# More source-block groups per destination, retuned overflow and edge capacities, and a new PSUM bank assignment in the layer phase

A Trainium2 kernel in raw Bass, reviewed for correctness before it was run.

## The reference

~~~python
import numpy as np
import jax
import jax.numpy as jnp
def _softmax(x, axis=-1):
    return jax.nn.softmax(x, axis=axis)
def _gelu(x):
    return jax.nn.gelu(x, approximate=True)
def _silu(x):
    return jax.nn.silu(x)
def _sigmoid(x):
    return jax.nn.sigmoid(x)
def _layernorm(x, axis=-1, eps=1e-05):
    m = jnp.mean(x, axis=axis, keepdims=True)
    v = jnp.var(x, axis=axis, keepdims=True)
    return (x - m) / jnp.sqrt(v + eps)
def _scatter_add(tgt, idx, src, axis=0):
    return tgt.at[idx].add(src)
def _segment_sum(src, seg, n):
    return jax.ops.segment_sum(src, seg, n)
kernel_name = 'mk_gnn_preln_d1_gnn_r16_8da1f6'
def setup_inputs(seed: int=0):
    np.random.seed(seed)
    _w = jnp.asarray
    def _rec_inputs():
        import jax
        import jax.numpy as jnp
        _gk = jax.random.key(seed)
        x = -0.000202 + 1 * jax.random.normal(jax.random.fold_in(_gk, 1), (6250, 64), jnp.float32)
        _s = jax.random.randint(jax.random.fold_in(_gk, 2), (100000,), 0, 6250, jnp.int32)
        _d = jax.random.randint(jax.random.fold_in(_gk, 3), (100000,), 0, 6250, jnp.int32)
        _loop = jnp.arange(6250, dtype=jnp.int32)
        src = jnp.concatenate([_s, _d, _loop])
        dst = jnp.concatenate([_d, _s, _loop])
        _o = jnp.argsort(dst, stable=True)
        src = src[_o]
        dst = dst[_o]
        edge_attr_64 = -5.16925e-05 + 1.00005 * jax.random.normal(jax.random.fold_in(_gk, 11), (206250, 64), jnp.float32)
        return (x, src, dst, edge_attr_64)
    x, src, dst, edge_attr_64 = _rec_inputs()
    def _L0_gnn_setup():
        import jax, jax.numpy as jnp
        import numpy as np
        N = 6250
        E = 100000
        C = 64
        H = 64
        L = 4
        EPS_MSG = 1e-07
        LN_EPS = 1e-05
        def _layernorm(x, g, b):
            mu = jnp.mean(x, axis=-1, keepdims=True)
            var = jnp.mean(jnp.square(x - mu), axis=-1, keepdims=True)
            return (x - mu) * jax.lax.rsqrt(var + LN_EPS) * g + b
        def _genconv(h, edge_attr, src, dst, w1, b1, g1, bb1, w2, b2, t):
            msg = jax.nn.relu(h[src] + edge_attr) + EPS_MSG
            m = msg * t
            seg_max = jax.lax.stop_gradient(jax.ops.segment_max(m, dst, num_segments=N))
            ex = jnp.exp(m - seg_max[dst])
            denom = jax.ops.segment_sum(ex, dst, num_segments=N)
            alpha = ex / (denom[dst] + 1e-16)
            agg = jax.ops.segment_sum(msg * alpha, dst, num_segments=N)
            out = h + agg
            z = jax.nn.relu(_layernorm(out @ w1 + b1, g1, bb1))
            return z @ w2 + b2
        key = jax.random.key(seed)
        ks = jax.random.split(key, 16)
        s = 0.05
        return {'x': jax.random.normal(ks[0], (N, C), jnp.float32), 'edge_index': jax.random.randint(ks[1], (2, E), 0, N, jnp.int32), 'edge_attr': jax.random.normal(ks[2], (E, C), jnp.float32), 'enc_node_w': jax.random.normal(ks[3], (C, H), jnp.float32) * s, 'enc_node_b': jnp.zeros((H,), jnp.float32), 'enc_edge_w': jax.random.normal(ks[4], (C, H), jnp.float32) * s, 'enc_edge_b': jnp.zeros((H,), jnp.float32), 'ln_g': jnp.ones((L, H), jnp.float32), 'ln_b': jnp.zeros((L, H), jnp.float32), 'mlp1_w': jax.random.normal(ks[5], (L, H, 2 * H), jnp.float32) * s, 'mlp1_b': jnp.zeros((L, 2 * H), jnp.float32), 'mlp_ln_g': jnp.ones((L, 2 * H), jnp.float32), 'mlp_ln_b': jnp.zeros((L, 2 * H), jnp.float32), 'mlp2_w': jax.random.normal(ks[6], (L, 2 * H, H), jnp.float32) * s, 'mlp2_b': jnp.zeros((L, H), jnp.float32), 't': jnp.ones((L,), jnp.float32)}
    _L0_gnn_all = _L0_gnn_setup()
    _L0_gnn_in = {k: v for k, v in _L0_gnn_all.items() if k in ('enc_node_w', 'enc_node_b', 'enc_edge_w', 'enc_edge_b', 'ln_g', 'ln_b', 'mlp1_w', 'mlp1_b', 'mlp_ln_g', 'mlp_ln_b', 'mlp2_w', 'mlp2_b', 't')}
    del _L0_gnn_all
    return {'x': x, 'src': src, 'dst': dst, 'edge_attr_64': edge_attr_64, 'L0_gnn_enc_node_w': _L0_gnn_in['enc_node_w'], 'L0_gnn_enc_node_b': _L0_gnn_in['enc_node_b'], 'L0_gnn_enc_edge_w': _L0_gnn_in['enc_edge_w'], 'L0_gnn_enc_edge_b': _L0_gnn_in['enc_edge_b'], 'L0_gnn_ln_g': _L0_gnn_in['ln_g'], 'L0_gnn_ln_b': _L0_gnn_in['ln_b'], 'L0_gnn_mlp1_w': _L0_gnn_in['mlp1_w'], 'L0_gnn_mlp1_b': _L0_gnn_in['mlp1_b'], 'L0_gnn_mlp_ln_g': _L0_gnn_in['mlp_ln_g'], 'L0_gnn_mlp_ln_b': _L0_gnn_in['mlp_ln_b'], 'L0_gnn_mlp2_w': _L0_gnn_in['mlp2_w'], 'L0_gnn_mlp2_b': _L0_gnn_in['mlp2_b'], 'L0_gnn_t': _L0_gnn_in['t']}
def reference(x, src, dst, edge_attr_64, L0_gnn_enc_node_w, L0_gnn_enc_node_b, L0_gnn_enc_edge_w, L0_gnn_enc_edge_b, L0_gnn_ln_g, L0_gnn_ln_b, L0_gnn_mlp1_w, L0_gnn_mlp1_b, L0_gnn_mlp_ln_g, L0_gnn_mlp_ln_b, L0_gnn_mlp2_w, L0_gnn_mlp2_b, L0_gnn_t):
    import jax
    import jax.numpy as jnp
    def _L0_gnn_ref(x, edge_index, edge_attr, enc_node_w, enc_node_b, enc_edge_w, enc_edge_b, ln_g, ln_b, mlp1_w, mlp1_b, mlp_ln_g, mlp_ln_b, mlp2_w, mlp2_b, t):
        import jax, jax.numpy as jnp
        import numpy as np
        N = 6250
        E = 100000
        C = 64
        H = 64
        L = 4
        EPS_MSG = 1e-07
        LN_EPS = 1e-05
        def _layernorm(x, g, b):
            mu = jnp.mean(x, axis=-1, keepdims=True)
            var = jnp.mean(jnp.square(x - mu), axis=-1, keepdims=True)
            return (x - mu) * jax.lax.rsqrt(var + LN_EPS) * g + b
        def _genconv(h, edge_attr, src, dst, w1, b1, g1, bb1, w2, b2, t):
            msg = jax.nn.relu(h[src] + edge_attr) + EPS_MSG
            m = msg * t
            seg_max = jax.lax.stop_gradient(jax.ops.segment_max(m, dst, num_segments=N))
            ex = jnp.exp(m - seg_max[dst])
            denom = jax.ops.segment_sum(ex, dst, num_segments=N)
            alpha = ex / (denom[dst] + 1e-16)
            agg = jax.ops.segment_sum(msg * alpha, dst, num_segments=N)
            out = h + agg
            z = jax.nn.relu(_layernorm(out @ w1 + b1, g1, bb1))
            return z @ w2 + b2
        src, dst = (edge_index[0], edge_index[1])
        h = x @ enc_node_w + enc_node_b
        e = edge_attr @ enc_edge_w + enc_edge_b
        h = _genconv(h, e, src, dst, mlp1_w[0], mlp1_b[0], mlp_ln_g[0], mlp_ln_b[0], mlp2_w[0], mlp2_b[0], t[0])
        for i in range(1, L):
            z = jax.nn.relu(_layernorm(h, ln_g[i], ln_b[i]))
            h = h + _genconv(z, e, src, dst, mlp1_w[i], mlp1_b[i], mlp_ln_g[i], mlp_ln_b[i], mlp2_w[i], mlp2_b[i], t[i])
        return jax.nn.relu(_layernorm(h, ln_g[0], ln_b[0]))
    edge_index = jnp.stack([src, dst])
    h = jnp.maximum(_layernorm(x, axis=-1), 0.0)
    x = x + _L0_gnn_ref(h, edge_index, edge_attr_64, L0_gnn_enc_node_w, L0_gnn_enc_node_b, L0_gnn_enc_edge_w, L0_gnn_enc_edge_b, L0_gnn_ln_g, L0_gnn_ln_b, L0_gnn_mlp1_w, L0_gnn_mlp1_b, L0_gnn_mlp_ln_g, L0_gnn_mlp_ln_b, L0_gnn_mlp2_w, L0_gnn_mlp2_b, L0_gnn_t)
    return x
_drawn_inputs = setup_inputs
def setup_inputs(seed=0):
    import zlib
    import numpy as np
    out = dict(_drawn_inputs(seed))
    spreads = {'L0_gnn_enc_node_b': (0.0, 0.1),
     'L0_gnn_enc_edge_b': (0.0, 0.1),
     'L0_gnn_ln_g': (1.0, 0.2),
     'L0_gnn_ln_b': (0.0, 0.1),
     'L0_gnn_mlp1_b': (0.0, 0.1),
     'L0_gnn_mlp_ln_g': (1.0, 0.2),
     'L0_gnn_mlp_ln_b': (0.0, 0.1),
     'L0_gnn_mlp2_b': (0.0, 0.1),
     'L0_gnn_t': (1.0, 0.2)}
    factors = {}
    for name, (base, spread) in spreads.items():
        noise = np.random.default_rng([zlib.crc32(name.encode()), seed]).standard_normal(out[name].shape)
        drawn = base * np.exp(spread * noise) if base else spread * noise
        out[name] = jnp.asarray(drawn.astype(out[name].dtype))
    for name, factor in factors.items():
        out[name] = (out[name] * factor).astype(out[name].dtype)
    return out
~~~

## The kernel before

This version passed the check below.

Parts that the change does not touch are left out, as marked.

~~~python
from contextlib import ExitStack
import numpy as np
import concourse.bass as bass
from concourse import mybir
from concourse.alu_op_type import AluOpType as ALU
FP32 = mybir.dt.float32
BF16 = mybir.dt.bfloat16
I32 = mybir.dt.int32
ACT = mybir.ActivationFunctionType
AX = mybir.AxisListType
EPS_MSG = 1e-07
LN_EPS = 1e-05
NEG = -3.0e38
RSQRT_SEED = 0x5F3759DF
OVER = (39, 23, 21, 20, 19, 19, 18, 18, 17, 17, 17, 16, 16, 16, 16, 15, 15, 15, 15, 14, 14, 14, 14,
        13, 13, 13, 13, 12, 12, 12, 12, 12, 11, 11, 11, 11, 10, 10, 10, 10, 9, 9, 9, 9, 8, 8, 7, 7, 6)
EDGES = (64,) + (54,) * 2 + (52,) * 2 + (50,) * 4 + (48,) * 8 + (46,) * 8 + (44,) * 10 + (42,) * 14
SCATTERED = 14
class Shapes:
    def __init__(self, nodes, edges, layers):
        self.N, self.E, self.L = nodes, edges, layers
        self.mid = edges // 2
        self.b_tile = (self.mid - 64) // 128
        self.tiles = (-(-self.mid // 128), -(-edges // 128) - self.b_tile)
        self.blocks = -(-(max(self.tiles) + 1) // 8) * 2
        self.NT = 4 * self.blocks
        self.pairs = -(-(nodes // 2 + 60) // 128)
        self.NP = 128 * self.pairs
        self.ns_hi = nodes // 2 + 40
        self.ns_lo = nodes - self.ns_hi
        self.front = self.NP - self.ns_lo
        assert self.ns_lo >= 128 * (self.pairs - 1) and self.ns_hi + self.NP < nodes + 128
        self.RP = 2 * self.NP + 128
        self.ND = -(-nodes // 128)
        self.NN = 128 * self.ND
        assert self.ND == len(OVER) == len(EDGES) == 2 * self.pairs - 1
        self.singles = 15
        self.groups = [(b, 1) for b in range(self.singles)]
        self.groups += [(b, 2) for b in range(self.singles, self.ND, 2)]
        self.G = len(self.groups)
        self.ones = [sum(n for _, n in self.groups[:s]) for s in range(self.G + 1)]
        assert self.ones[-1] == self.ND and self.G == 32
        self.sorted = [d // 2 if d % 2 else self.ND - 1 - d // 2 for d in range(self.ND)]
        self.place = [self.sorted.index(b) for b in range(self.ND)]
        self.V = [OVER[b] for b in self.sorted]
        self.K = [EDGES[b] for b in self.sorted]
        self.S = [self.G + v for v in self.V]
        self.SP = max(self.S)
        self.voff = [sum(self.V[:d]) for d in range(self.ND + 1)]
        self.units = [(0,)] + [(d, d + 1) for d in range(1, self.ND, 2)]
        self.where = {d: (u, i) for u, ds in enumerate(self.units) for i, d in enumerate(ds)}
        self.RT = self.NN + 1
        self.TC = -(--(-edges // 128) // 127)
        self.CH = 128 * self.TC
        self.NC = -(-edges // 512)
        self.SB = -(-(edges + 64) // 2048)
        self.at = [128 * sum(self.S[:d]) for d in range(self.ND + 1)]
        self.put = self.place[-SCATTERED:]
        rest = self.place[:-SCATTERED]
        self.matched = [(rest[0],)] + list(zip(rest[1::2], rest[2::2]))
        assert SCATTERED % 2 == 0 and len({self.K[d] for d in self.put}) == 1
PACK = {}
_at = 0
for _n, _w in (("w1", 256), ("w2", 64), ("b1", 256), ("b2", 128), ("g", 128),
               ("b", 128), ("g1", 1), ("bb1", 1), ("t", 1), ("flip", 1), ("move", 1)):
    PACK[_n] = (_at, _at + _w)
    _at += _w
PACK_COLS = _at
CONST = {}
_at = 0
for _n, _w in (("ident", 128), ("iota", 128), ("be", 128), ("prow", 2),
               ("base", 32), ("full", 49), ("iota1", 128), ("we", 128), ("wn", 128), ("bn", 128), ("cen", 128),
               ("ms", 2), ("lower", 128), ("shift", 128), ("wrap", 128), ("node", 49),
               ("bins", 64), ("most_v", 49), ("most_k", 49), ("real", 49)):
    CONST[_n] = (_at, _at + _w)
    _at += _w
CONST_COLS = _at
KEEP_COLS = CONST["wn"][0]
class Count:
    def __init__(self, sem):
        self.sem, self.n = sem, 0
    def __call__(self, ins, by=1):
        ins.then_inc(self.sem, by)
        self.n += by
        return self.n
class Landed:
    def __init__(self, sem):
        self.sem, self.n = sem, 0
    def __call__(self, ins):
        ins.then_inc(self.sem, 16)
        self.n += 16
        return self.sem, self.n
def scratch(nc, S, T):
    def dram(name, shape, dt=FP32):
        T[name] = nc.dram_tensor(name, shape, dt, kind="Internal").ap()
    dram("tbl", [2 * S.RP, 64])
    dram("slotd", [128 * S.CH, 1], I32)
    dram("ovd", [128 * S.CH, 1])
    dram("srt", [S.NN, 4])
    dram("zraw", [S.NN, 64])
    dram("ztab", [2 * S.RT, 160])
    dram("enc", [2048 * S.SB, 64])
    dram("ecell", [S.at[-1] + 128 * S.K[S.put[0]], 64])
    dram("ohd", [S.ND, 128, 128 * S.ones[-1]], BF16)
def build(nc, S, T):
    PE, VE, AE, GP, SP = nc.tensor, nc.vector, nc.scalar, nc.gpsimd, nc.sync
    ND, G = S.ND, S.G
    top = ExitStack()
    def sb(name, shape, dt=FP32, ctx=None):
        return (ctx or top).enter_context(nc.sbuf_tensor(name, shape, dt))
    with top:
        sems = [top.enter_context(nc.semaphore(f"m{i}")) for i in range(56)]
        assert [s.num for s in sems] == list(range(sems[0].num, sems[0].num + len(sems)))
        names = iter(sems)
        pe_s, ve_s, ae_s = (next(names) for _ in range(3))
        ld_s = [next(names) for _ in range(8)]
        st_s = [next(names) for _ in range(8)]
# ... lines 118 to 131 left out
        bank = [top.enter_context(nc.psum_tensor(f"bank{i}", [128, 512], FP32)) for i in range(8)]
        keep = sb("keep", [128, KEEP_COLS])
        pack = sb("pack", [128, PACK_COLS])
        kept = {n: keep[:, a:b] for n, (a, b) in CONST.items() if b <= KEEP_COLS}
        ident, iota, be, prow, base, full, iota1, we = (
            kept[n] for n in ("ident", "iota", "be", "prow", "base", "full", "iota1", "we"))
        w1, w2, b1, b2, lng, lnb, g1, bb1, tcol, flip, move = (
            pack[:, a:b] for a, b in PACK.values())
# ... lines 140 to 212 left out
        def encode_edges(P, A, ctx, begin):
# ... lines 214 to 226 left out
            for b in range(S.SB):
# ... lines 228 to 234 left out
                for q in range(8):
                    k = PE.matmul(
                        bank[2 * (b % 2) + q // 4][:, 128 * (q % 4):128 * (q % 4) + 128],
                        ea[:, b % 4, 128 * q:128 * q + 128], we, start=True, stop=True)
                k_enc[b] = P(k)
                AE.wait_ge(pe_s, k_enc[b])
                if b >= 4:
                    awaits(AE, es_at[b - 4])
                for q in (0, 1):
                    k_ev[b] = A(AE.copy(es[:, b % 4, 512 * q:512 * q + 512],
                                        bank[2 * (b % 2) + q][:, :]))
                AE.wait_ge(ae_s, k_ev[b])
                es_at[b] = es_l[b % 4](AE.dma_start(
# ... lines 248 to 251 left out
        def prepare():
            P, V, A = fresh()
            W = S.CH + 128
            with ExitStack() as pc:
# ... lines 256 to 313 left out
                for _ in range(24):
                    PE.matmul(bank[7][:, 0:128], one[:, :], one[:, :], start=True, stop=True)
                awaits(PE, got_c, got_x)
                groups = [(g, min(4, S.pairs - g)) for g in range(0, S.pairs, 4)]
                k_q, k_v, k_p, k_m = {}, {}, {}, {}
                def variances(i):
                    g, n = groups[i]
                    PE.wait_ge(ae_s, k_q[i])
                    for q in range(n):
                        j = g + q
                        k_v[i] = P(PE.matmul(bank[7][:, 2 * j:2 * j + 2],
                                             sq[:, i % 2, 128 * q:128 * q + 128], c["ms"],
                                             start=True, stop=True))
                def encode(i):
# ... lines 328 to 330 left out
                    for j in range(g, g + n):
                        k_p[i] = P(PE.matmul(
                            bank[5 + i % 2][:, 128 * (j - g):128 * (j - g) + 128],
                            xr[:, 128 * j:128 * j + 128], c["wn"], start=True, stop=True))
                for i, (g, n) in enumerate(groups):
                    c0, w = 128 * g, 128 * n
                    if i >= 2:
                        PE.wait_ge(ae_s, k_q[i - 2])
                    k = P(PE.matmul(bank[i % 2][:, 0:w], c["cen"], xt[:, c0:c0 + w],
                                    start=True, stop=True))
                    if i:
                        variances(i - 1)
                    AE.wait_ge(pe_s, k)
                    if i >= 2:
                        AE.wait_ge(pe_s, k_v[i - 2])
                    A(AE.activation(sq[:, i % 2, 0:w], bank[i % 2][:, 0:w], ACT.Square))
                    k_q[i] = A(AE.activation(xr[:, c0:c0 + w], bank[i % 2][:, 0:w], ACT.Relu))
                variances(len(groups) - 1)
                encoding = encode_edges(P, A, pc, lambda: [(ae_s, k_q[len(groups) - 1])])
# ... lines 350 to 393 left out
                vwait(k)
                k = V(VE.tensor_scalar(sh2, sh[:, :], float(S.singles), None, ALU.add))
                vwait(k)
                k = V(VE.tensor_scalar(sh2, sh2, 1, None, ALU.logical_shift_right))
# ... lines 398 to 405 left out
                N = S.CH + 64
# ... lines 407 to 429 left out
                PE.wait_ge(ve_s, k_rp)
                PE.matmul(bank[4][:, 0:ND], c["shift"], nod[:, 2, 0:ND], start=True, stop=False)
                k_sh = P(PE.matmul(bank[4][:, 0:ND], c["wrap"], nod[:, 2, 1:ND + 1],
                                   start=False, stop=True))
                VE.wait_ge(pe_s, k_sh)
                k_re = V(VE.tensor_copy(rend, bank[4][:, 0:ND]))
                k_e = V(VE.tensor_scalar(tmp[:, :], bank[4][:, 0:ND], -1.0, 0.0, ALU.add, ALU.max))
                vwait(k_e)
                k_oi = V(VE.tensor_copy(ni[:, 1, :], tmp[:, :]))
# ... lines 439 to 476 left out
                for d in S.put:
                    c_at = zero_l(SP.dma_start(T["ecell"][S.at[d]:S.at[d + 1], :].rearrange(
                        "(p s) f -> p (s f)", p=128), clr[:, 0:64 * S.S[d]]))
                V(VE.tensor_tensor(nb[:, :], c["bn"], be, ALU.add))
                VE.wait_ge(pe_s, k_v[len(groups) - 1])
                k = V(VE.tensor_scalar(mu[:, 0, :], bank[7][:, 0:n2], LN_EPS, None, ALU.add))
                k = straight(rsqrt_steps(V, mu[:, 0, :], mu[:, 1, :], mu[:, 2, :], mu[:, 3, :],
                                         mui[:, :], k))
                vwait(k)
                for i, (g, n) in enumerate(groups):
                    encode(i)
                    VE.wait_ge(pe_s, k_p[i])
                    k_m[i] = V(VE.tensor_tensor(
                        zs[:, g:g + n, :].rearrange("p j (s f) -> p (j s) f", s=2),
                        bank[5 + i % 2][:, 0:128 * n].rearrange("p (a f) -> p a f", f=64),
                        mu[:, 1, 2 * g:2 * g + 2 * n][:, :, None].broadcast_to([128, 2 * n, 64]),
                        ALU.mult))
                vwait(k_m[len(groups) - 1])
                k_zo = V(VE.tensor_tensor(zo[:, :, :], zs[:, :, :], nb[:, None, :].broadcast_to(
                    [128, S.pairs, 128]), ALU.add))
                k_zz = V(VE.tensor_tensor(zs[:, :, :], zs[:, :, :], c["bn"][:, None, :]
                                          .broadcast_to([128, S.pairs, 128]), ALU.add))
                SP.wait_ge(ve_s, k_zz)
# ... lines 500 to 526 left out
                NB = 64 * ND
                flat = key[:, :, :].rearrange("p a b -> p (a b)")[:, 0:NB]
                ohr = flat.rearrange("p (b d) -> p b d", b=64)
                zero = eq[:, :, :].rearrange("p a b -> p (a b)")[:, 0:NB]
                before = xt[:, 0:NB]
                total, scan = (t.rearrange("p a w -> p (a w)")[:, 0:NB] for t in (
                    ints[:, :, :].bitcast(FP32), floats[:, :, :]))
                k_zero = V(VE.memset(zero, 0.0))
# ... lines 535 to 543 left out
                k_b, k_t = {}, {}
                for i, a in enumerate(range(0, NB, 512)):
                    w = min(512, NB - a)
                    if i >= 2:
                        PE.wait_ge(ae_s, k_b[i - 2])
                        PE.wait_ge(ve_s, k_t[i - 2])
                    PE.matmul(bank[4 + i % 2][:, 0:w], lowb[:, :], flat[:, a:a + w],
                              start=True, stop=True)
                    k = P(PE.matmul(bank[6 + i % 2][:, 0:w], oneb[:, :], flat[:, a:a + w],
                                    start=True, stop=True))
                    AE.wait_ge(pe_s, k)
                    k_b[i] = A(AE.copy(before[:, a:a + w], bank[4 + i % 2][:, 0:w]))
                    VE.wait_ge(pe_s, k)
                    k_t[i] = V(VE.tensor_copy(total[:, a:a + w], bank[6 + i % 2][:, 0:w]))
                vwait(V.n)
                k = V(VE.tensor_tensor_scan(scan, total, zero, 0.0,
# ... lines 560 to 609 left out
                PE.wait_ge(ve_s, k)
                k = P(PE.matmul(bank[4][:, 0:5], one[:, :], bad[:, 0:5], start=True, stop=True))
                VE.wait_ge(pe_s, k)
                k = V(VE.tensor_reduce(tot[:, 0:1], bank[4][:, 0:5], AX.X, ALU.add))
                vwait(k)
                k = V(VE.tensor_scalar(tot[:, 1:2], tot[:, 0:1], 0.0, None, ALU.is_equal))
# ... lines 616 to 648 left out
        def lay(z, npd, wri, dci, outi, ovi, yc):
            P, V, A = fresh()
            units = S.matched
            last = len(units) - 1
            K = [S.K[ds[0]] for ds in units]
            M = [S.S[ds[0]] for ds in units]
            KP, MP = ([len(ds) * v[u] for u, ds in enumerate(units)] for v in (K, M))
            assert max(KP) <= 128 and max(MP) <= 128
            rpi = sb("rpi", [128, ND], I32, yc)
            cmb = sb("cmb", [128, 2, 2, 64], I32, yc)
# ... lines 659 to 663 left out
            WIDE = 102
# ... lines 665 to 672 left out
            cb = sb("cb", [128, 4, 512], BF16, yc)
            oh = sb("oh_lay", [128, 128 * S.ones[-1]], BF16, yc)
            cm_l, ed_l = ([Landed(s) for s in gq_s[a:a + 2]] for a in (4, 8))
            zg_l, oh_l = Landed(gq_s[6]), [Landed(s) for s in st_s[1:4]]
# ... lines 677 to 694 left out
            k_dci = V(VE.tensor_copy(dci[:, :], srt[:, :, 2]))
            V(VE.tensor_tensor(npd[:, :], full, srt[:, :, 1], ALU.subtract))
            V(VE.tensor_scalar(wri[:, :], srt[:, :, 2], float(S.RT + 1), None, ALU.add))
            V(VE.tensor_scalar(outi[:, :], srt[:, :, 2], float(S.front), None, ALU.add))
# ... lines 699 to 709 left out
            n_fill, n_hot, n_four = [0], [0], [0]
            fours = [list(range(a, min(a + 4, S.singles))) for a in range(0, S.singles, 4)]
            fours += [list(range(a, min(a + 4, G))) for a in range(S.singles, G, 4)]
            pieces = [0, S.singles, S.singles + 8]
            def fetch(u):
                for i, d in enumerate(units[u]):
# ... lines 716 to 731 left out
            def fill(work, to, *waits):
                m = n_fill[0]
                n_fill[0] += 1
                if m >= 4:
                    PE.wait_ge(ae_s, k["ev"][m - 4])
                q, src = work(bank[4 + m % 4])
                q = P(q)
                AE.wait_ge(pe_s, q)
                for w in waits:
                    AE.wait_ge(*w)
                k["ev"][m] = A(AE.copy(to, src(bank[4 + m % 4])))
                return q, k["ev"][m]
            def turn_codes(u):
# ... lines 745 to 782 left out
            def spread(u):
# ... lines 784 to 787 left out
                def slots(i):
# ... lines 789 to 793 left out
                    k["hot"][g] = V(VE.tensor_tensor(
                        hot[0:kp, g % 3, 0:n, 0:mp],
                        iota1[0:kp, None, 0:mp].broadcast_to([kp, n, mp]),
                        kct[0:kp, a:a + n][:, :, None].broadcast_to([kp, n, mp]), ALU.is_equal))
                for i in (0, 1):
# ... lines 799 to 849 left out
            def matrices(d, own):
                if n_four[0]:
                    VE.wait_ge(pe_s, k["bc"][n_four[0] - 1])
                k_lc = V(VE.tensor_tensor(lct[:, :], own[:, 0:G], base, ALU.subtract))
                k["split", d] = V(VE.tensor_copy(ovi[:, S.voff[d]:S.voff[d + 1]],
                                                 own[:, G:S.S[d]]))
                then = []
                for four in fours + [None, None]:
                    if four:
# ... lines 859 to 864 left out
                        for j, s in enumerate(four):
                            q = PE.matmul(bank[m % 4][:, 128 * j:128 * j + 128],
                                          lct[:, s:s + 1].broadcast_to([128, 128]),
                                          idb[:, :], start=True, stop=True)
# ... lines 869 to 873 left out
                        wave = cb[:, m % 4, 0:w]
                        k["cast"][m] = A(AE.copy(wave, bank[m % 4][:, 0:w]))
                    if len(then) == 2 or then and not four:
                        compare(d, *then.pop(0))
                    if four:
                        then.append((m, four, wide, wave))
                    yield
            def compare(d, m, four, wide, wave):
                VE.wait_ge(ae_s, k["cast"][m])
                part = max(i for i in range(3) if pieces[i] <= four[0])
                if four[0] == pieces[part] and part in at["oh"]:
                    awaits(VE, at["oh"][part])
                to = oh[:, 128 * S.ones[four[0]]:128 * S.ones[four[-1] + 1]]
                if wide == 1:
                    q = V(VE.tensor_scalar(to, wave, prow[:, 0:1], None, ALU.is_equal))
# ... lines 889 to 895 left out
                if four[-1] + 1 == (pieces + [G])[part + 1]:
                    SP.wait_ge(ve_s, q)
                    a, b = (128 * S.ones[(pieces + [G])[part + i]] for i in (0, 1))
                    at["oh"][part] = oh_l[part](SP.dma_start(T["ohd"][d, :, a:b], oh[:, a:b]))
            def fetch_half(j, h):
# ... lines 901 to 941 left out
            def scattering():
# ... lines 943 to 946 left out
                for j in range(SCATTERED):
                    if j + 1 < SCATTERED:
                        fetch_slots(j + 1)
                    for e in range(KS):
# ... lines 951 to 955 left out
                        at["sc"][j, h] = sc_l[h](GP.indirect_dma_start(
                            T["ecell"], bass.IndirectOffsetOnAxis(ap=ptg[:, j % 2, e:e + 1],
                                                                  axis=0),
                            prows[:, h, a:a + 64], None))
                        if e == 5 and j:
                            fetch_half(j, 1)
                        if e == half + 5 and j + 1 < SCATTERED:
                            fetch_half(j + 1, 0)
                            targets(j + 1)
                        yield
            def put_matrices(j):
# ... lines 967 to 970 left out
                for a in range(0, S.S[d], 20):
# ... lines 972 to 975 left out
                    q = V(VE.tensor_tensor(
                        now, iota1[:, a:a + n][:, :, None].broadcast_to([128, n, KS]),
                        psk[:, r, :][:, None, :].broadcast_to([128, n, KS]), ALU.is_equal))
                    vwait(q)
# ... lines 980 to 1010 left out
            making, share = iter(()), 0.0
            owed, n_put = [0.0], 0
            def make():
                owed[0] += share
                while owed[0] >= 1:
                    owed[0] -= 1
                    next(making, None)
            for u in range(len(units)):
                for _ in spread(u):
                    make()
                scatter(each)
                ahead = iter(())
                if u < last:
                    turn_codes(u + 1)
                    ahead = turn_edges(u + 1)
                for _ in two_to_one(ahead, turn_back(u)):
                    make()
                scatter(each)
                if u + 2 <= last:
                    fetch(u + 2)
                for _ in making:
                    pass
                put = n_put < SCATTERED and n_put in k["ptg"]
                making = chained(*([put_matrices(n_put)] if put else []), unit_matrices(u))
                n_put += put
                per = len(fours) + 2
                share = 1.1 * (len(units[u]) * per + put * (per + 2)) / steps
            for _ in making:
                pass
            for _ in scatters:
                pass
            for j in range(n_put, SCATTERED):
                for _ in put_matrices(j):
                    pass
            awaits(SP, *(at["cell"][u] for u in (last - 1, last)), *at["oh"].values(), at["z"],
                   *(at["sc"][SCATTERED - 1, h] for h in (0, 1)))
            vwait(V.n)
            clear_all()
        def layer(number, tag, args):
            (z, h, npd, wri, dci, outi, ovi, xb, gb, mx, top_x, cm, ds, nt, zb, zr) = args
            final = tag == "last"
            P, V, A = fresh()
            lc = ExitStack()
            with lc:
                n_ep, ep_slots = 3, 24
                n_gp = 4
                ep = sb("ep_" + tag, [128, n_ep, ep_slots, 128], FP32, lc)
                oh = sb("oh_" + tag, [128, 2, 128 * S.ones[-1]], BF16, lc)
                xg = zr if final else None
                gps = bank[0:4]
                both, NA, NB = bank[4:6], bank[6], bank[7]
                pk_l = Landed(pk_s)
                ohl_l = [Landed(s) for s in st_s[2:4]]
                zp_l = Landed(st_s[5])
                ga_l = [Landed(s) for s in gq_s[0:2]]
                zs_l = [Landed(s) for s in gq_s[2:4]]
                xg_l = [Landed(s) for s in gq_s[6:8]]
                xl_l = [Landed(s) for s in gq_s[8:10]]
                k = {n: {} for n in ("add", "pass", "over", "topx", "sub", "exp", "mul", "sums",
                                     "fold", "cm", "node")}
                at = {n: {} for n in ("x", "oh", "g", "xg")}
                def x_of(d, a, b):
                    return xb[d % 2][:, 64 * a:64 * b]
                def slices(d):
                    n = -(-S.S[d] // ep_slots)
                    w = 4 * -(-S.S[d] // (4 * n))
                    return [(a, min(S.S[d], a + w)) for a in range(0, S.S[d], w)]
                ring_of, ring_user = {}, []
                def ring(d, i):
                    if (d, i) not in ring_of:
                        ring_of[d, i] = len(ring_user)
                        ring_user.append((d, i))
                    return ring_of[d, i] % n_ep
                def load_x(d):
                    if d >= 2:
                        SP.wait_ge(ve_s, k["mul"][d - 2])
                    at["x"][d] = xl_l[d % 2](SP.dma_start(
                        x_of(d, 0, S.S[d]), T["ecell"][S.at[d]:S.at[d + 1], :].rearrange(
                            "(p s) f -> p (s f)", p=128)))
                def load_oh(d):
                    if d >= 2:
                        SP.wait_ge(pe_s, k["pass"][d - 2])
                    at["oh"][d] = ohl_l[d % 2](SP.dma_start(
                        oh[:, d % 2, :], T["ohd"][d]))
                def gathers(d):
                    if d >= 2:
                        GP.wait_ge(ve_s, k["over"][d - 2])
                    for v in range(S.V[d]):
                        i = S.voff[d] + v
                        at["g"][d] = ga_l[d % 2](GP.indirect_dma_start(
                            gb[d % 2][:, 64 * v:64 * v + 64], None, T["ztab"],
                            bass.IndirectOffsetOnAxis(ap=ovi[:, i:i + 1], axis=0)))
                def passes(d, j):
                    if j == 0:
                        awaits(PE, at["oh"][d])
                    if (d, j) in before_pass:
                        PE.wait_ge(ve_s, before_pass[d, j])
                    for s in range(8 * j, min(G, 8 * j + 8)):
                        b0, n = S.groups[s]
                        for b in range(b0, b0 + n):
                            at_oh = 128 * (S.ones[s] + b - b0)
                            for part in range(3):
                                q = PE.matmul(
                                    gps[j % n_gp][:, 64 * (s % 8):64 * (s % 8) + 64],
                                    oh[:, d % 2, at_oh:at_oh + 128],
                                    zp[:, b, 64 * part:64 * part + 64],
                                    start=(b == b0 and part == 0),
                                    stop=(b == b0 + n - 1 and part == 2), skip_group_check=True)
                    k["pass"][d] = P(q)
                    k["pass"][d, j] = k["pass"][d]
                before_pass = {}
                def add(d, j):
# ... lines 1123 to 1126 left out
                    x = x_of(d, lo, hi)
                    k["add"][d] = V(VE.tensor_tensor(x, gps[j % n_gp][:, 0:64 * (hi - lo)], x,
                                                     ALU.add))
                    nxt = (d, j + n_gp) if j + n_gp < JS else (d + 1, j % n_gp)
                    before_pass[nxt] = k["add"][d]
                JS = -(-G // 8)
# ... lines 1133 to 1171 left out
                def mul(d, i):
# ... lines 1173 to 1179 left out
                    PE.wait_ge(ve_s, k["mul"][d, i])
                    if i == 0 and d >= 2:
                        PE.wait_ge(ve_s, k["fold"][d - 2])
                    rows = ep[:, r, :, :].rearrange("p s f -> p (s f)")
                    for c in range(a, b, 4):
                        w = 128 * min(4, b - c)
                        q = PE.matmul(both[d % 2][:, 0:w], ident, rows[:, 128 * (c - a):128 * (c - a) + w],
                                      start=(c == 0), stop=(c + 4 >= S.S[d]),
                                      skip_group_check=True)
                    k["sums"][d, i] = P(q)
                def fold(d):
# ... lines 1191 to 1194 left out
                    k["fold"][d] = V(VE.tensor_reduce(
                        ds[:, u % 2, i, :], both[d % 2][:, :].rearrange("p (g c) -> p c g", g=4),
                        AX.X, ALU.add))
                k["node", "den"], k["node", "z"], k["node", "out"] = {}, {}, {}
                zs_at = {}
                def node_unit(u):
                    blocks = S.units[u]
                    D, Q = ds[:, u % 2, :, 0:64], ds[:, u % 2, :, 64:128]
# ... lines 1203 to 1227 left out
                    PE.wait_ge(ve_s, q)
                    q = P(PE.transpose(NB[:, 0:128],
                                       na[:, 0, :, :].rearrange("p s f -> p (s f)"), ident))
                    AE.wait_ge(pe_s, q)
                    q = A(AE.copy(ot[:, :], NB[:, 0:128]))
                    PE.matmul(NA[:, 0:256], ident, b1, start=True, stop=False)
                    yield
                    PE.wait_ge(ae_s, q)
                    q = P(PE.matmul(NA[:, 0:256], ot[:, :], w1, start=False, stop=True))
                    yield "linear1"
                    VE.wait_ge(pe_s, q)
                    q = yield from norm(V, A, NA[:, 0:256].rearrange("p (s c) -> p s c", s=2),
                                        128, hb)
                    yield "normed"
                    PE.wait_ge(ae_s, q)
                    for s in (0, 1):
                        q = P(PE.transpose(NB[:, 128 * s:128 * s + 128], hb[:, s, :], ident))
                    PE.matmul(NA[:, 0:128], ident, b2, start=True, stop=False,
                              skip_group_check=True)
                    yield "turned"
                    AE.wait_ge(pe_s, q)
                    q = A(AE.activation(yt[:, :, :], NB[:, 0:256].rearrange(
                        "p (s c) -> p s c", s=2), ACT.Relu, bias=bb1, scale=g1))
                    PE.wait_ge(ae_s, q)
                    for s in (0, 1):
                        q = P(PE.matmul(NA[:, 64 * s:64 * s + 64], yt[:, s, :], w2,
                                        start=False, stop=True, skip_group_check=True))
                    yield "linear2"
                    VE.wait_ge(pe_s, q)
                    q = V(VE.tensor_tensor(h[:, u, :], h[:, u, :], NA[:, 0:128], ALU.add))
                    yield
                    vwait(q)
# ... lines 1260 to 1312 left out
                def steps(n, last):
                    for _ in range(n):
                        if now["unit"] and now["part"] != last:
                            part = next(now["unit"], "end")
                            if part == "gap":
# ... lines 1318 to 1354 left out
                for d in range(ND):
                    if d + 1 < ND:
# ... lines 1357 to 1359 left out
                        load_x(d + 1)
                    if final and d % 2 == 0:
                        fetch_out(d // 2)
                    for j in range(JS):
# ... lines 1364 to 1369 left out
                    for _ in most(d):
                        steps(1, "normed")
                    ready = d and S.where[d - 1][0] != S.where[d][0]
                    steps(99, "end" if ready else "turned")
                    n = len(slices(d))
# ... lines 1375 to 1399 left out
        def general_layers(gs):
            NP, NT = S.NP, S.NT
            X, (MT, RT, SG, IO, NA, NB) = bank[0:2], bank[2:8]
            tbl = T["tbl"]
            ga_s, tb_s = gq_s, st_s[0:2]
# ... lines 1405 to 1410 left out
            gcst = sb("gcst", [128, CONST_COLS], FP32, gs)
            we, wn, bn, cen, ms = (gcst[:, slice(*CONST[n])] for n in ("we", "wn", "bn", "cen",
                                                                       "ms"))
            ti = sb("ti", [128, 128], FP32, gs)
# ... lines 1415 to 1422 left out
            P, V, A = fresh()
            with ExitStack() as pc:
# ... lines 1425 to 1464 left out
                for e in (PE, VE):
                    e.wait_ge(ld_s[1], 16)
                    e.wait_ge(x_s, 64)
                k_nb = V(VE.tensor_tensor(nb[:, :], bn, be, ALU.add))
                vwait(k_nb)
                for g in range(0, S.pairs, 4):
                    n = min(4, S.pairs - g)
                    w = 128 * n
                    PE.wait_ge(ve_s, V.n)
                    k = P(PE.matmul(X[0][:, 0:w], cen, xt[:, 128 * g:128 * g + w],
                                    start=True, stop=True))
                    AE.wait_ge(pe_s, k)
# ... lines 1477 to 1479 left out
                    for q in range(n):
                        PE.matmul(NA[:, 2 * q:2 * q + 2], sq[:, 128 * q:128 * q + 128], ms,
                                  start=True, stop=True)
                        k = P(PE.matmul(MT[:, 128 * q:128 * q + 128],
                                        xr[:, 128 * q:128 * q + 128], wn, start=True, stop=True))
                    VE.wait_ge(pe_s, k)
                    c = 2 * n
                    k = V(VE.tensor_scalar(mu[:, 0, 0:c], NA[:, 0:c], LN_EPS, None, ALU.add))
                    k = straight(rsqrt_steps(V, mu[:, 0, 0:c], mu[:, 1, 0:c], mu[:, 2, 0:c],
                                             mu[:, 3, 0:c], mui[:, 0:c], k))
# ... lines 1490 to 1499 left out
                    k = V(VE.tensor_tensor(z[:, g:g + n, :], z[:, g:g + n, :],
                                           bn[:, None, :].broadcast_to([128, n, 128]), ALU.add))
                    SP.wait_ge(ve_s, k)
                    for s in (0, 1):
# ... lines 1504 to 1515 left out
            def node_pair(j, cnt, row0, n_io):
                P, V, A = cnt
# ... lines 1518 to 1520 left out
                for s in (0, 1):
                    k_t = P(PE.transpose(NA[:, 128 * s:128 * s + 128], acc2[:, s, cols], ident))
                AE.wait_ge(pe_s, k_t)
                k_ds = A(AE.copy(ds[:, :, :], NA[:, 0:256].rearrange("p (s c) -> p s c", s=2)))
                yield
                D, Q = ds[:, :, 0:64], ds[:, :, 64:128]
# ... lines 1527 to 1542 left out
                PE.wait_ge(ve_s, k_o)
                q = P(PE.transpose(NB[:, 0:128], na[:, 0, :, :].rearrange("p s f -> p (s f)"),
                                   ident))
                AE.wait_ge(pe_s, q)
                k_ot = A(AE.copy(ot[:, :], NB[:, 0:128]))
                yield
                PE.wait_ge(ae_s, k_ot)
                k_w1 = P(PE.matmul(NA[:, 0:256], ot[:, :], w1, start=True, stop=True))
                yield
                VE.wait_ge(pe_s, k_w1)
# ... lines 1553 to 1596 left out
            def general():
                with ExitStack() as gc:
# ... lines 1599 to 1617 left out
                    def one_tile(sweep, s, t):
                        P, V, A = fresh()
# ... lines 1620 to 1699 left out
            with nc.Fori(0, S.L) as number:
# ... lines 1701 to 1704 left out
                P, V, A = fresh()
# ... lines 1706 to 1726 left out
def lay_out(S, a):
    N, E, NP, NT = S.N, S.E, S.NP, S.NT
# ... lines 1729 to 1800 left out
def kernel(**inputs):
# ... lines 1802 to 1804 left out
    S = Shapes(a["x"].shape[0], a["src"].shape[0], a["L0_gnn_t"].shape[0])
    laid = lay_out(S, a)
    nc = bacc.Bacc("TRN2", target_bir_lowering=False, num_devices=1)
    T = {k: nc.dram_tensor("in_" + k, list(v.shape), mybir.dt.from_np(v.dtype),
                           kind="ExternalInput").ap() for k, v in laid.items()}
    T["out"] = nc.dram_tensor("out_0", [S.front + S.NN, 64], FP32, kind="ExternalOutput").ap()
# ... lines 1811 to 1815 left out
~~~

## The change

The change raises the number of single-block source groups from 15 to 23, so each destination row has 36 regular slots instead of 32 and fewer edges spill into the indirectly gathered overflow slots. The `OVER` and `EDGES` capacities and the width of the `base` constant are adjusted to match. A destination block now needs five passes of eight groups, so the pass ring grows to five PSUM banks. To make room, the two node-phase work areas `NA` and `NB`, each at most 256 columns wide, become the two halves of bank 7.

~~~diff
--- before.py
+++ after.py
@@ -11,11 +11,11 @@
 EPS_MSG = 1e-07
 LN_EPS = 1e-05
 NEG = -3.0e38
 RSQRT_SEED = 0x5F3759DF
-OVER = (39, 23, 21, 20, 19, 19, 18, 18, 17, 17, 17, 16, 16, 16, 16, 15, 15, 15, 15, 14, 14, 14, 14,
-        13, 13, 13, 13, 12, 12, 12, 12, 12, 11, 11, 11, 11, 10, 10, 10, 10, 9, 9, 9, 9, 8, 8, 7, 7, 6)
-EDGES = (64,) + (54,) * 2 + (52,) * 2 + (50,) * 4 + (48,) * 8 + (46,) * 8 + (44,) * 10 + (42,) * 14
+OVER = (36, 22, 20, 20, 19, 18, 17, 17, 17, 16, 16, 15, 15, 15, 15, 14, 14, 14, 14, 13, 13, 13, 13,
+        12, 12, 12, 12, 11, 11, 11, 11, 11, 11, 10, 10, 10, 10, 10, 9, 9, 9, 8, 8, 8, 8, 7, 7, 6, 5)
+EDGES = (64,) + (54,) * 2 + (52,) * 2 + (50,) * 6 + (48,) * 6 + (46,) * 8 + (44,) * 10 + (42,) * 14
 SCATTERED = 14
 class Shapes:
     def __init__(self, nodes, edges, layers):
         self.N, self.E, self.L = nodes, edges, layers
@@ -33,14 +33,14 @@
         self.RP = 2 * self.NP + 128
         self.ND = -(-nodes // 128)
         self.NN = 128 * self.ND
         assert self.ND == len(OVER) == len(EDGES) == 2 * self.pairs - 1
-        self.singles = 15
+        self.singles = 23
         self.groups = [(b, 1) for b in range(self.singles)]
         self.groups += [(b, 2) for b in range(self.singles, self.ND, 2)]
         self.G = len(self.groups)
         self.ones = [sum(n for _, n in self.groups[:s]) for s in range(self.G + 1)]
-        assert self.ones[-1] == self.ND and self.G == 32
+        assert self.ones[-1] == self.ND and self.G == 36
         self.sorted = [d // 2 if d % 2 else self.ND - 1 - d // 2 for d in range(self.ND)]
         self.place = [self.sorted.index(b) for b in range(self.ND)]
         self.V = [OVER[b] for b in self.sorted]
         self.K = [EDGES[b] for b in self.sorted]
@@ -68,9 +68,9 @@
 PACK_COLS = _at
 CONST = {}
 _at = 0
 for _n, _w in (("ident", 128), ("iota", 128), ("be", 128), ("prow", 2),
-               ("base", 32), ("full", 49), ("iota1", 128), ("we", 128), ("wn", 128), ("bn", 128), ("cen", 128),
+               ("base", 36), ("full", 49), ("iota1", 128), ("we", 128), ("wn", 128), ("bn", 128), ("cen", 128),
                ("ms", 2), ("lower", 128), ("shift", 128), ("wrap", 128), ("node", 49),
                ("bins", 64), ("most_v", 49), ("most_k", 49), ("real", 49)):
     CONST[_n] = (_at, _at + _w)
     _at += _w
@@ -1052,14 +1052,14 @@
             P, V, A = fresh()
             lc = ExitStack()
             with lc:
                 n_ep, ep_slots = 3, 24
-                n_gp = 4
+                n_gp = 5
                 ep = sb("ep_" + tag, [128, n_ep, ep_slots, 128], FP32, lc)
                 oh = sb("oh_" + tag, [128, 2, 128 * S.ones[-1]], BF16, lc)
                 xg = zr if final else None
-                gps = bank[0:4]
-                both, NA, NB = bank[4:6], bank[6], bank[7]
+                gps = bank[0:5]
+                both, NA, NB = bank[5:7], bank[7][:, 0:256], bank[7][:, 256:512]
                 pk_l = Landed(pk_s)
                 ohl_l = [Landed(s) for s in st_s[2:4]]
                 zp_l = Landed(st_s[5])
                 ga_l = [Landed(s) for s in gq_s[0:2]]
~~~

## The check

The check is the build for the chip, then a run in the instruction-level simulator with its race detector on. The run must end, and the outputs must be finite and agree with the reference within bounds. The ways it can end:

A. it passes
B. a data race: two accesses to the same memory (SBUF, PSUM or DRAM) that nothing orders, a PSUM bank conflict among them
C. a semaphore race: a wait that different increments can meet, or an increment or clear that is not ordered with a wait and can change what the wait sees
D. deadlock or hang: instructions wait on each other for ever, whether the build finds the cycle, the simulator stops, or the run times out
E. NaN or inf turns up in an output or on the way
F. wrong values: finite, but they differ from the reference by more than the check allows
G. a read of memory that was never written or still holds another tile's data, or an access out of bounds
H. the build refuses the kernel: no space, an operand or instruction that the hardware rules do not allow, or a check of the builder such as low-precision accumulation
I. the chip stops the program with an error

## The review, before the run

**Capacities and grouping.** `OVER` has 23 + 26 = 49 entries and `EDGES` has 1+2+2+6+6+8+10+14 = 49. With `singles = 23` there are 23 + 13 = 36 groups, and `ones[-1]` is still 49, so both asserts hold. The `(b + singles) >> 1` mapping gives group 23 for blocks 23 and 24, as needed. The overflow sum falls from 676 to 634.

**Matched units.** Pairs are (1,2), (3,4), up to (33,34), and every `EDGES` run boundary falls between pairs. The widest pair has `MP` = 2·(36+22) = 116 and `KP` = 108, both at most 128. `WIDE = 102` is used in omitted code, but the earlier version already had `MP` = 110 and 104 above it.

**One-hot pieces.** The fours now end at 22, then start at 23, 27, 31 and 35. `pieces` is [0, 23, 31], so each piece starts and ends on a four. `oh` keeps its 128·49 columns.

**Slices.** `SP` is 72. For S=72 there are three slices of 24, for S=49 slices of 20, for S=41 slices of 24. None exceeds `ep_slots`.

**Pass ring.** `JS` = 5 and `n_gp` = 5, so `nxt` is always `(d + 1, j)`, which uses the same bank `gps[j]`. `PE.wait_ge(ve_s, before_pass[d, j])` orders the VectorE add before the overwrite. The last pass covers four groups through `min(G, 8 * j + 8)`.

**`both`.** It moves to banks 5 and 6. The wait on `k["fold"][d - 2]` still protects reuse, and no other layer tile uses these banks.

**Space.** `xb` grows by about 512 bytes over two buffers if sized by `SP`. `gb` shrinks if sized by the largest overflow. `base` adds 16 bytes. Overflow of SBUF looks unlikely, though some sizes, such as `clr`, are not shown.

**Bank 7: least trust.** `NA` and `NB` used to be separate banks, and the node pipeline relied on that. It now has `NB` as columns 256–511 and `NA` as columns 0–255 of one bank. The order in `node_unit` is:

- PE transposes into `NB[:, 0:128]`, count q.
- ScalarE does `AE.wait_ge(pe_s, q)` and then `AE.copy(ot[:, :], NB[:, 0:128])`.
- PE immediately issues `PE.matmul(NA[:, 0:256], ident, b1, start=True, stop=False)`.

The `PE.wait_ge(ae_s, q)` for that copy comes only after the bias matmul and a `yield`. Nothing orders the ScalarE read of bank 7 against the PE write of bank 7. Both cover all 128 partitions, so all four quadrants are shared.

The same shape recurs at the second linear layer. PE transposes two halves into `NB`, then issues the `b2` matmul into `NA[:, 0:128]`. ScalarE waits only for the transposes before `AE.activation(yt..., NB[:, 0:256]...)`.

The columns are disjoint, but that does not help. The Trainium skill's PSUM page says that two engines on one bank and quadrant collide even at different columns, and must be guarded by bank. The early bias matmuls overlapped the evacuation safely only while the areas lay in different banks.

**Written bits.** `start=True` on `b1` or `b2` clears the bits of all of bank 7, but the transposes in `NB` are already complete and do not accumulate. No `NB` transpose falls between a bias matmul and its `start=False` partner, since one node unit runs at a time. Values would be right if timing were benign, so an unordered access is the more likely report than a wrong number.

**Other node-phase orderings.** The second `NB` transposes wait on the final ScalarE count of `norm`, after the `NA` reads. The next unit's transpose waits on a later VectorE count than the `h` update that reads `NA`. These remain ordered.

If the race detector compared only bytes, the version could pass. The check names bank conflicts, so the two unguarded pairs should be caught in the first layer's first node unit.

Chances: A 13%, B 74%, C 1%, D 2%, E 1%, F 3%, G 2%, H 3%, I 1%.

Forecast: B

## The result

The version failed with a data race.

~~~text
PsumBankConflict: PSUM bank conflict (core 0): Activation READ(bank7) and the earlier PE WRITE(bank7) both use PSUM bank 7, partitions 0-31, and nothing orders them: the earlier instruction is PE instruction #7786 and engine Activation is only synchronized with PE instructions through #7785. Two engines may not access one 2048-byte PSUM bank within the same 32-partition quadrant at the same time, reads included and whether or not their bytes overlap (here partitions 0-127 on PE and 0-127 on Activation): the bank is one single-ported RAM per partition and the hardware does not arbitrate. On trn2 the NEFF runs to completion and NRT reports TRAINIUM_NC_ERROR_TYPE_PSUM_COLLISION (NRT_EXEC_COMPLETED_WITH_ERR, code 1004), a colliding read can return corrupted data and a colliding Activation or DVE write is mostly dropped; measured for every pairing of a PE write, an Activation read or write and a DVE read or write in one block, clean across quadrants and across banks. Order the two with a semaphore wait, or put them on different banks. (neuron-cc's scheduler fences such pairs, in a pass concourse does not run; Tile serializes the accesses to each PSUM bank.)
Prior Instruction I-23439 :  PE Matmult out=[dt.float32@bank7_set:[[512, 128], [1, 256]]] in=[dt.float32@pack_set+320:[[965, 128], [1, 256]], dt.float32@keep_set:[[727, 128], [1, 128]]] start_tensor_calc=True stop_tensor_calc=False tile_size=(128, 128) tile_position=(0, 0) 
Current Instruction I-23438 : ACT TensorCopy wait:S[m0]>=18 out=[dt.float32@ot_set:[[128, 128], [1, 128]]] in=[dt.float32@bank7_set+256:[[512, 128], [1, 128]]]  update:S[m2]++1
~~~

## The repair

A later version passed the same check. Against the failing version:

~~~diff
--- before.py
+++ after.py
@@ -1224,37 +1224,37 @@
                     vwait(q)
                     zz = z[:, u, :].rearrange("p (s f) -> p s f", s=2)
                     q = V(VE.tensor_tensor(na[:, 0, :, :], na[:, 3, :, :], zz, ALU.add))
                     yield
                     PE.wait_ge(ve_s, q)
                     q = P(PE.transpose(NB[:, 0:128],
                                        na[:, 0, :, :].rearrange("p s f -> p (s f)"), ident))
                     AE.wait_ge(pe_s, q)
                     q = A(AE.copy(ot[:, :], NB[:, 0:128]))
-                    PE.matmul(NA[:, 0:256], ident, b1, start=True, stop=False)
                     yield
                     PE.wait_ge(ae_s, q)
+                    PE.matmul(NA[:, 0:256], ident, b1, start=True, stop=False)
                     q = P(PE.matmul(NA[:, 0:256], ot[:, :], w1, start=False, stop=True))
                     yield "linear1"
                     VE.wait_ge(pe_s, q)
                     q = yield from norm(V, A, NA[:, 0:256].rearrange("p (s c) -> p s c", s=2),
                                         128, hb)
                     yield "normed"
                     PE.wait_ge(ae_s, q)
                     for s in (0, 1):
                         q = P(PE.transpose(NB[:, 128 * s:128 * s + 128], hb[:, s, :], ident))
-                    PE.matmul(NA[:, 0:128], ident, b2, start=True, stop=False,
-                              skip_group_check=True)
                     yield "turned"
                     AE.wait_ge(pe_s, q)
                     q = A(AE.activation(yt[:, :, :], NB[:, 0:256].rearrange(
                         "p (s c) -> p s c", s=2), ACT.Relu, bias=bb1, scale=g1))
                     PE.wait_ge(ae_s, q)
+                    PE.matmul(NA[:, 0:128], ident, b2, start=True, stop=False,
+                              skip_group_check=True)
                     for s in (0, 1):
                         q = P(PE.matmul(NA[:, 64 * s:64 * s + 64], yt[:, s, :], w2,
                                         start=False, stop=True, skip_group_check=True))
                     yield "linear2"
                     VE.wait_ge(pe_s, q)
                     q = V(VE.tensor_tensor(h[:, u, :], h[:, u, :], NA[:, 0:128], ALU.add))
                     yield
                     vwait(q)
                     q = yield from norm(V, A, h[:, u, :].rearrange("p (s f) -> p s f", s=2), 64,
~~~

## Which parts matter

Each of these was run through the same check:

- only the part of the repair at lines 1233 to 1236 (from `PE.matmul(NA[:, 0:256], ident, b1, start=True, stop=False)`) of the failing version: failed with a data race, as before
- only the part of the repair at lines 1245 to 1246 (from `PE.matmul(NA[:, 0:128], ident, b2, start=True, stop=False,`) of the failing version: failed with a data race, as before
- only the part of the repair at lines 1252 to 1252 (from `for s in (0, 1):`) of the failing version: failed with a data race, as before
- the repair without its part at lines 1233 to 1236 (from `PE.matmul(NA[:, 0:256], ident, b1, start=True, stop=False)`) of the failing version: failed with a data race, as before
- the repair without its part at lines 1245 to 1246 (from `PE.matmul(NA[:, 0:128], ident, b2, start=True, stop=False,`) of the failing version: failed with a data race, as before
- the repair without its part at lines 1252 to 1252 (from `for s in (0, 1):`) of the failing version: gave wrong values ("output 0 (6250, 64): relative error 1.703e-01 (under 2e-2 is asked for); farthest at (2452, 16): 2.3441638946533203 for 1.4397845268249512")

## Why

**The layout change.** Before, the layer phase used banks 0–3 for `gps`, 4–5 for `both`, 6 for `NA` and 7 for `NB`, all eight. With `JS` = 5 the change gives `gps` five banks and `both` two, so one bank remains. `NA` becomes `bank[7][:, 0:256]` and `NB` becomes `bank[7][:, 256:512]`. The byte ranges are disjoint, but the bank is shared.

**The lines that conflict.** They lie in `node_unit`, which the change does not edit:

- PE transposes into `NB[:, 0:128]`, and `P(...)` counts it.
- ScalarE does `AE.wait_ge(pe_s, q)` and then `q = A(AE.copy(ot[:, :], NB[:, 0:128]))`.
- PE has `PE.matmul(NA[:, 0:256], ident, b1, start=True, stop=False)` next in its stream. Its `PE.wait_ge(ae_s, q)` on that copy comes only afterwards.

ScalarE's wait covers the transpose and no more, and PE does not wait for ScalarE before the bias matmul. The copy and the matmul can therefore touch bank 7 together. The `yield` only lets the builder emit other code, and orders no engines.

**The tool message.** The earlier instruction is a matmul that reads `pack_set+320` and writes 256 columns at the start of `bank7`. In `PACK`, `w1` takes 256 columns and `w2` takes 64, so column 320 is `b1`. The later one is the ScalarE copy of 128 columns from `bank7_set+256` into `ot_set`. "Activation is only synchronized with PE instructions through #7785", while the matmul is #7786. In code order #7785 fits the transpose just before it.

**The second place.** After `"normed"`, two transposes fill `NB`. PE then issues the `b2` matmul into `NA[:, 0:128]`, while ScalarE reads `NB[:, 0:256]` in its `activation` and waits only for the transposes.

**The repair.**

- The part at 1233 to 1236 moves the `b1` matmul below `PE.wait_ge(ae_s, q)`, so the copy has finished with the bank. Without this part the run still raced.
- The parts at 1245 to 1246 and 1252 together move the `b2` matmul below the wait on the activation. With the early `b2` matmul left in place the run still raced, although `b1` was cured. The message of that run is not printed; by elimination it is the `b2` pair.
- With the early `b2` matmul removed and none put back at 1252, the run gave wrong values, relative error 1.703e-01. The second linear layer then lacks both its bias and the `start=True` that opened its group.

Each part alone still raced, since at least the `b1` pair or the `b2` pair remained. All three are needed. The repair cures the fault: the existing semaphore waits now order the accesses, and no check is switched off. The price is that the bias matmuls no longer overlap the evacuations.

`OVER`, `EDGES`, `singles`, `base` and the five-bank pass ring are kept unchanged by the repair, which passed, so they are not the fault. Their part in it is that the fifth pass bank, bank 4, moved `both` onto bank 6, which `NA` had.

**Not settled.** The run without line 1252 does not show whether the `w2` matmuls overwrote without a bias or added to old contents of `NA`. Separate banks for `NA` and `NB` would also separate the accesses.

## On a chip

It can do harm when the two accesses overlap in time. The Trainium skill's PSUM page reports, as measured on trn2, that a TensorE write and a ScalarE read in one bank and quadrant raise `PSUM_COLLISION` even at disjoint columns: the run ends with status 1004 and the read can return wrong data. How often this kernel's timing would bring the two together is not shown.

## The review in hindsight

The review was right, and named both conflicting pairs. The deciding step was to reread the untouched `node_unit` under the new meaning of `NA` and `NB`, and to ask what orders the ScalarE read against PE's next write: "The `PE.wait_ge(ae_s, q)` for that copy comes only after the bias matmul and a `yield`." It then refused the comfort of disjoint columns by applying the rule per bank and quadrant.

The first pair is the one in the tool message. The second is borne out by the run that kept the early `b2` matmul and still raced. The orderings it passed as safe, such as the pass ring and the `h` update, all stand in the version that passed.

## What to carry to other kernels

When two PSUM work areas that had their own banks are packed into one, recheck every pair of accesses to them by different engines, in the unchanged code too: disjoint columns do not keep two engines apart, so look for a semaphore wait on the earlier access's completion, or for different banks or quadrants. Look first for a matmul issued early to overlap an evacuation, and see whether PE's wait on the evacuating engine stands before or after it. When such a matmul is moved, carry its `start=True` and its term along: with the `b1` matmul moved, leaving out the `b2` matmul here gave wrong values in place of the race report.
